# A change to a kernel

A Trainium2 kernel in Tile for eight cores. Each change is traced through the code before it is run; then its result is given, and at the end why.

## The inputs

From the reference program:

~~~python
kernel_name = 'mk_xattn_ffn_d1_seqx_r4_ec5ece'
~~~

The reference program's inputs, by name, type and shape, before any split over the cores:

~~~text
x: bfloat16 [8, 512, 256]
ctx_1024: bfloat16 [8, 1601, 256]
L0_xattn_Wq: bfloat16 [256, 256]
L0_xattn_bq: bfloat16 [256]
L0_xattn_Wk: bfloat16 [256, 256]
L0_xattn_bk: bfloat16 [256]
L0_xattn_Wv: bfloat16 [256, 256]
L0_xattn_bv: bfloat16 [256]
L0_xattn_Wo: bfloat16 [256, 256]
L0_xattn_bo: bfloat16 [256]
L0_ffn_w_gate: bfloat16 [704, 256]
L0_ffn_w_up: bfloat16 [704, 256]
L0_ffn_w_down: bfloat16 [256, 704]
~~~

## The kernel

This version passes the check below.

~~~python
from contextlib import ExitStack
import concourse.bass as bass
from concourse import mybir
from concourse.masks import make_identity
F32 = mybir.dt.float32
BF = mybir.dt.bfloat16
I32 = mybir.dt.int32
ALU = mybir.AluOpType
ACTF = mybir.ActivationFunctionType
AX = mybir.AxisListType
ALL = ("core_a", "core_b", "hbm")
B, S, D, SK, H, HD, FI = 8, 512, 256, 1601, 16, 16, 704
NT = 13
HORD = (0, 2, 4, 6, 1, 3, 5, 7)
GROUPS = [list(range(8))]
BIG = float(2**22)
SHRINK = 1.0 + 2.0**-20
def input_shard_spec():
    return {
        "x": (ALL, None, None),
        "ctx_1024": (ALL, None, None),
        "L0_ffn_w_gate": (ALL, None),
        "L0_ffn_w_up": (ALL, None),
        "L0_ffn_w_down": (ALL, None),
    }
def kernel(tc, ins, outs):
    nc = tc.nc
    with tc.sbuf_pool(name="const", bufs=1) as cp, tc.sbuf_pool(
        name="work", bufs=3
    ) as wp, tc.sbuf_pool(name="single", bufs=1) as lp, tc.sbuf_pool(name="pt", bufs=5) as ptp, tc.psum_pool(
        name="psA", bufs=1
    ) as psA, tc.tile_pool(
        name="dr", bufs=1, space=bass.MemoryType.DRAM
    ) as dp:
        _kernel(tc, nc, ins, outs, cp, lp, wp, ptp, psA, dp)
def _kernel(tc, nc, ins, outs, cp, lp, wp, ptp, psA, dp):
    x_d, ctx_d, out_d = ins["x"], ins["ctx_1024"], outs[0]
    ET = mybir.EngineType
    every = {ET.PE, ET.Activation, ET.DVE, ET.Pool}
    es = ExitStack()
    es.enter_context(tc.manual_schedule(engines=every))
    V, A, G, T = nc.vector, nc.scalar, nc.gpsimd, nc.tensor
    xs = cp.tile([128, 4, D], BF, name="xs")
    xsrc = x_d[0].rearrange("(t p) d -> p t d", p=128)
    wnat = {k: cp.tile([128, 2, D], BF, name="n" + k) for k in ("Wq", "Wk", "Wv", "Wo")}
    cx = cp.tile([128, 12, D], BF, name="cx")
    cxl = cp.tile([65, D], BF, name="cxl")
    csrc = ctx_d[0, 0:1536].rearrange("(p t) d -> p t d", t=12)
    bcol = cp.tile([128, 4, 2], BF, name="bcol")
    bo_b = cp.tile([128, D], BF, name="bo_b")
    wsh = cp.tile([128, 3, 11, 16], BF, name="wsh")
    def wload(eng, k):
        eng.dma_start(out=wnat[k][:], in_=ins["L0_xattn_" + k][:, :].rearrange("(b p) d -> p b d", p=128))
    def bload(i, k):
        nc.sync.dma_start(
            out=bcol[:, i], in_=ins["L0_xattn_" + k][:].rearrange("(b p) -> p b", p=128), allow_slow_non_contiguous=True
        )
    nc.sync.dma_start(out=xs[:, 0:2], in_=xsrc[:, 0:2])
    wload(A, "Wk")
    nc.sync.dma_start(out=cx[:, 0:4], in_=csrc[:, 0:4])
    wload(nc.sync, "Wq")
    bload(0, "bq")
    bload(1, "bk")
    wload(nc.sync, "Wv")
    nc.sync.dma_start(out=cx[:, 4:8], in_=csrc[:, 4:8])
    nc.sync.dma_start(out=cx[:, 8:12], in_=csrc[:, 8:12])
    nc.sync.dma_start(out=cxl[:], in_=ctx_d[0, 1536:1601])
    nc.sync.dma_start(out=xs[:, 2:4], in_=xsrc[:, 2:4])
    for i, k in enumerate(("w_gate", "w_up", "w_down")):
        nc.sync.dma_start(
            out=wsh[:, i], in_=ins["L0_ffn_" + k][:, :].flatten().rearrange("(p n c) -> p n c", p=128, c=16)
        )
    wload(nc.sync, "Wo")
    bload(2, "bv")
    nc.sync.dma_start(out=bo_b[:], in_=ins["L0_xattn_bo"][:].unsqueeze(0).to_broadcast([128, D]))
    warm = cp.tile([128, 1], F32, name="warm")
    mhalf = cp.tile([128, 4], F32, name="mhalf")
    G.memset(mhalf[:], -0.5)
    pows = cp.tile([128, 2], F32, name="pows")
    G.memset(pows[:, 0:1], -0.5)
    G.memset(pows[:, 1:2], 0.5)
    A.activation(out=warm[:], in_=mhalf[:, 0:1], func=ACTF.Exp)
    ident = cp.tile([128, 128], BF, name="ident")
    make_identity(nc, ident[:])
    pi = cp.tile([128, 1], I32, name="pi")
    G.iota(pi[:], pattern=[[0, 1]], base=0, channel_multiplier=1)
    vaug = cp.tile([128, NT, H, HD + 1], BF, name="vaug")
    V.tensor_scalar(out=pi[:], in0=pi[:], scalar1=16, scalar2=4, op0=ALU.bitwise_and, op1=ALU.logical_shift_right)
    msk = cp.tile([128, 2], F32, name="msk")
    V.tensor_copy(out=msk[:, 1:2], in_=pi[:])
    V.tensor_scalar(out=msk[:, 0:1], in0=msk[:, 1:2], scalar1=-1.0, scalar2=1.0, op0=ALU.mult, op1=ALU.add)
    bcf = cp.tile([128, 2, 2], F32, name="bcf")
    bqm = cp.tile([128, 2, 2], F32, name="bqm")
    def rstd(mv, n):
        ve = wp.tile([128, 2], F32, name="ve", tag="ve")
        r = wp.tile([128, 2], F32, name="rs", tag="rs")
        G.tensor_scalar(out=ve[:, :n], in0=mv[:, :n, 1], scalar1=1e-5, scalar2=1.0, op0=ALU.add, op1=ALU.mult)
        G.tensor_tensor(out=r[:, :n], in0=ve[:, :n], in1=mhalf[:, :n], op=ALU.pow)
        return r
    xn = cp.tile([128, 4, D], BF, name="xn")
    def ln1(t0):
        st = wp.tile([128, 2, 6], F32, name="st", tag="st")
        mv = wp.tile([128, 2, 2], F32, name="mv", tag="mv")
        for t in range(2):
            V.bn_stats(out=st[:, t], in_=xs[:, t0 + t])
        for t in range(2):
            V.bn_aggr(out=mv[:, t], in_=st[:, t])
        r1 = rstd(mv, 2)
        yield
        for t in range(2):
            V.tensor_scalar(
                out=xn[:, t0 + t], in0=xs[:, t0 + t], scalar1=mv[:, t, 0:1], scalar2=r1[:, t : t + 1], op0=ALU.subtract, op1=ALU.mult
            )
    def act_copy(out, in_):
        A.activation(out=out, in_=in_, func=ACTF.Copy)
    def dve_copy(out, in_):
        V.tensor_copy(out=out, in_=in_)
    wT = {k: cp.tile([128, 2, D], BF, name="T" + k) for k in wnat}
    xnT = cp.tile([128, 2, S], BF, name="xnT")
    qz = cp.tile([128, 2, 2, S], BF, name="qz")
    cT = cp.tile([128, 2, SK], BF, name="cT")
    kT = cp.tile([128, 2, SK], BF, name="kT")
    mstack = ExitStack()
    mpool = None
    def m_tile(shape, dt, name):
        return mpool.tile(shape, dt, name=name, tag="m")
    def wtrans(k, pt, copy):
        ps = pt([128, 2, 256], BF, "wtp")
        for ki in range(2):
            for ob in range(2):
                T.transpose(out=ps[:, ki, ob * 128 : ob * 128 + 128], in_=wnat[k][:, ob, ki * 128 : ki * 128 + 128], identity=ident[:])
        copy(wT[k][:], ps[:])
    def xtrans(t0, pt, copy):
        ps = pt([128, 2, 256], BF, "xtp")
        for ki in range(2):
            for t in range(2):
                T.transpose(out=ps[:, ki, t * 128 : t * 128 + 128], in_=xn[:, t0 + t, ki * 128 : ki * 128 + 128], identity=ident[:])
        copy(xnT[:, :, t0 * 128 : t0 * 128 + 256], ps[:])
    def qproj(b, q0, pt, split):
        ps = pt([128, 256], F32, "qps")
        for ki in range(2):
            T.matmul(ps[:], lhsT=wT["Wq"][:, ki, b * 128 : b * 128 + 128], rhs=xnT[:, ki, q0 : q0 + 256], start=ki == 0, stop=ki == 1)
        V.tensor_scalar(out=qz[:, b, 0, q0 : q0 + 256], in0=ps[:], scalar1=bcf[:, 0, b : b + 1], scalar2=msk[:, 0:1], op0=ALU.add, op1=ALU.mult)
        if split:
            A.activation(out=qz[:, b, 1, q0 : q0 + 256], in_=ps[:], func=ACTF.Identity, scale=msk[:, 1:2], bias=bqm[:, b, 1:2])
        else:
            V.tensor_scalar(out=qz[:, b, 1, q0 : q0 + 256], in0=ps[:], scalar1=bcf[:, 0, b : b + 1], scalar2=msk[:, 1:2], op0=ALU.add, op1=ALU.mult)
    def ctrans(c, pt, copies):
        n = 512 if c < 3 else 65
        o = c * 512
        ps = pt([128, 2, 512], BF, "ctp")
        for ki in range(2):
            for j in range(4 if c < 3 else 1):
                src = cx[:, 4 * c + j] if c < 3 else cxl[:]
                m = 128 if c < 3 else 65
                T.transpose(out=ps[:, ki, j * 128 : j * 128 + m], in_=src[:, ki * 128 : ki * 128 + 128], identity=ident[:m, :m])
        if len(copies) == 1:
            copies[0](cT[:, :, o : o + n], ps[:, :, :n])
        else:
            for ki in range(2):
                copies[ki](cT[:, ki, o : o + n], ps[:, ki, :n])
    def kproj(c, b, pt, act):
        n = 512 if c < 3 else 65
        o = c * 512
        ps = pt([128, 512], F32, "kps")
        for ki in range(2):
            T.matmul(ps[:, :n], lhsT=wT["Wk"][:, ki, b * 128 : b * 128 + 128], rhs=cT[:, ki, o : o + n], start=ki == 0, stop=ki == 1)
        if act:
            A.activation(out=kT[:, b, o : o + n], in_=ps[:, :n], func=ACTF.Identity, bias=bcf[:, 1, b : b + 1])
        else:
            V.tensor_scalar(out=kT[:, b, o : o + n], in0=ps[:, :n], scalar1=bcf[:, 1, b : b + 1], scalar2=None, op0=ALU.add)
    def vproj(t0, pt, copy):
        nj, m = (2, 128) if t0 < 12 else (1, 65)
        ps = pt([128, 2, H, HD], F32, "vps")
        for j in range(nj):
            kk = (t0 + j) * 128
            for ki in range(2):
                T.matmul(ps[:m, j], lhsT=cT[:, ki, kk : kk + m], rhs=wT["Wv"][:, ki], start=ki == 0, stop=ki == 1)
        copy(vaug[:m, t0 : t0 + nj, :, :HD], ps[:m, :nj])
    with tc.psum_pool(name="psP", bufs=6) as psP:
        def p_tile(shape, dt, name):
            return psP.tile(shape, dt, name=name, tag="p")
        ln = ln1(0)
        next(ln)
        G.memset(vaug[:, :, :, HD : HD + 1], 1.0)
        wtrans("Wk", p_tile, act_copy)
        ctrans(0, p_tile, (act_copy, dve_copy))
        wtrans("Wq", p_tile, act_copy)
        for _ in ln:
            pass
        V.tensor_copy(out=bcf[:], in_=bcol[:, 0:2])
        V.tensor_tensor(out=bqm[:], in0=bcf[:, 0].unsqueeze(2).to_broadcast([128, 2, 2]), in1=msk[:].unsqueeze(1).to_broadcast([128, 2, 2]), op=ALU.mult)
        kproj(0, 0, p_tile, True)
        xtrans(0, p_tile, dve_copy)
        qproj(0, 0, p_tile, True)
        wtrans("Wv", p_tile, dve_copy)
    def quant_steps(src, dst, nb, floor, tag, wp=wp):
        P = 128
        am = wp.tile([P, nb], F32, name="am", tag="am" + tag)
        sc = wp.tile([P, nb], F32, name="sc", tag="sc" + tag)
        rs = wp.tile([P, nb], F32, name="rq", tag="rq" + tag)
        t = wp.tile([P, nb, 16], F32, name="qt", tag="qt" + tag)
        M = wp.tile([P, nb, 16], F32, name="qM", tag="qM" + tag)
        V.tensor_reduce(out=am[:], in_=src, axis=AX.X, op=ALU.max, apply_absolute_value=True)
        V.tensor_scalar(out=sc[:], in0=am[:], scalar1=1.0 / 6.0, scalar2=floor, op0=ALU.mult, op1=ALU.max)
        V.tensor_scalar(out=rs[:], in0=sc[:], scalar1=SHRINK, scalar2=None, op0=ALU.mult)
        yield
        V.reciprocal(out=rs[:], in_=rs[:])
        V.tensor_tensor(out=t[:], in0=src, in1=rs[:].unsqueeze(2).to_broadcast([P, nb, 16]), op=ALU.mult)
        yield
        V.tensor_scalar(out=M[:].bitcast(I32), in0=t[:].bitcast(I32), scalar1=0x7FFFFFFF, scalar2=None, op0=ALU.bitwise_and)
        V.tensor_scalar(out=M[:], in0=M[:], scalar1=1.0, scalar2=BIG, op0=ALU.max, op1=ALU.mult)
        G.tensor_tensor(out=t[:], in0=t[:], in1=M[:], op=ALU.add)
        G.tensor_tensor(out=t[:], in0=t[:], in1=M[:], op=ALU.subtract)
        G.tensor_tensor(out=dst, in0=t[:], in1=sc[:].unsqueeze(2).to_broadcast([P, nb, 16]), op=ALU.mult)
    def quant(*args):
        for _ in quant_steps(*args):
            pass
    gT = cp.tile([128, 2, 2, FI], BF, name="gT")
    dT = cp.tile([128, 6, D], BF, name="dT")
    gn = [cp.tile([128, 6, D], BF, name="gn%d" % k) for k in range(2)]
    dn = cp.tile([128, 2, FI], BF, name="dn")
    wq_s = cp.tile([128, 528], BF, name="wq_s")
    def weights_gather():
        wall = cp.tile([128, 8, 528], BF, name="wall")
        with tc.collective(replica_groups=GROUPS, shared_outs=[wall[:]], sems=1) as cc:
            inc = cc.remote_dma_broadcast_einops(wall[:], wq_s[:], remote_sem=cc.sems[0], repeat="R p f -> S p R f")
            cc.wait_inc(cc.sems[0], inc, acquire=[wall[:]])
        wd = dp.tile([3, 8, 128, 176], BF, name="wd")
        for k in range(3):
            nc.sync.dma_start(out=wd[k].rearrange("r p f -> p r f"), in_=wall[:, :, k * 176 : k * 176 + 176])
        wfl = wd[:].rearrange("k r p f -> k (r p f)")
        for k in range(2):
            gsrc = wfl[k].rearrange("(o d) -> o d", d=D)
            nc.sync.dma_start(out=gn[k][:, 0:5], in_=gsrc[0:640].rearrange("(t p) d -> p t d", p=128))
            nc.sync.dma_start(out=gn[k][0:64, 5], in_=gsrc[640:704])
        nc.sync.dma_start(out=dn[:], in_=wfl[2].rearrange("(b p i) -> p b i", b=2, p=128))
    def gtrans(k, ki, hh):
        ps = m_tile([128, 384], BF, "gtp")
        n = 384 if hh == 0 else 320
        for t in range(3):
            m = min(128, n - t * 128)
            T.transpose(out=ps[:, t * 128 : t * 128 + m], in_=gn[k][:m, 3 * hh + t, ki * 128 : ki * 128 + 128], identity=ident[:m, :m])
        V.tensor_copy(out=gT[:, ki, k, 384 * hh : 384 * hh + n], in_=ps[:, :n])
    def dtrans(hh):
        ps = m_tile([128, 2, D], BF, "dtp")
        for j in range(2):
            t = 2 * hh + j
            m = 128 if t < 5 else 64
            for b in range(2):
                T.transpose(out=ps[:m, j, b * 128 : b * 128 + 128], in_=dn[:, b, t * 128 : t * 128 + m], identity=ident[:])
        if hh < 2:
            V.tensor_copy(out=dT[:, 2 * hh : 2 * hh + 2], in_=ps[:])
        else:
            V.tensor_copy(out=dT[:, 4], in_=ps[:, 0])
            V.tensor_copy(out=dT[:64, 5], in_=ps[:64, 1])
    crow = cp.tile([128, D], F32, name="crow_sb")
    xr = cp.tile([128, 4, D], F32, name="xr")
    def const_row():
        ps = m_tile([128, D], F32, "crow")
        for ki in range(2):
            T.matmul(ps[:], lhsT=bcol[:, 2, ki : ki + 1].to_broadcast([128, 128]), rhs=wT["Wo"][:, ki], start=ki == 0, stop=ki == 1)
        V.tensor_tensor(out=crow[:], in0=ps[:], in1=bo_b[:], op=ALU.add)
        for t in range(4):
            G.tensor_tensor(out=xr[:, t], in0=xs[:, t], in1=crow[:], op=ALU.add)
    def rest():
        mt, dc = m_tile, dve_copy
        vproj(0, mt, dc)
        yield
        vproj(2, mt, dc)
        yield
        wqs = quant_steps(wsh[:].rearrange("p k n c -> p (k n) c"), wq_s[:].rearrange("p (n c) -> p n c", c=16), 33, 1e-12, "w", lp)
        for c in (1, 2, 3):
            ctrans(c, mt, (dc,))
            yield
            kproj(c, 0, mt, False)
            if c == 1:
                next(wqs)
            yield
            vproj(4 * c, mt, dc)
            if c == 1:
                next(wqs)
            yield
            if c < 3:
                vproj(4 * c + 2, mt, dc)
                if c == 1:
                    for _ in wqs:
                        pass
                    weights_gather()
                yield
        qproj(1, 0, mt, False)
        yield
        ln = ln1(2)
        next(ln)
        for c in range(4):
            kproj(c, 1, mt, False)
            if c == 2:
                for _ in ln:
                    pass
            yield
        xtrans(2, mt, dc)
        yield
        qproj(0, 256, mt, False)
        yield
        qproj(1, 256, mt, False)
        yield
        wtrans("Wo", mt, dc)
        yield
        const_row()
        yield
        for k in range(2):
            for ki in range(2):
                gtrans(k, ki, 0)
                yield
                gtrans(k, ki, 1)
                yield
        for hh in range(3):
            dtrans(hh)
            yield
    def gather(qt, y):
        ev = cp.tile([128, 8, D], BF, name="every%d" % qt)
        with tc.collective(replica_groups=GROUPS, shared_outs=[ev[:]], sems=1) as cc:
            inc = cc.remote_dma_broadcast_einops(ev[:], y[:], remote_sem=cc.sems[0], repeat="R p f -> S p R f")
            cc.wait_inc(cc.sems[0], inc, acquire=[ev[:]])
        nc.sync.dma_start(out=out_d[:, qt * 128 : qt * 128 + 128, :].rearrange("r p d -> p r d"), in_=ev[:])
    def ffn(qt, O, lag=5):
        def transp(src, o, n):
            ps = m_tile([128, n, 128], BF, "ftp")
            w = src.shape[1] - 128 * (n - 1)
            for i in range(n):
                m = 128 if i < n - 1 else w
                T.transpose(out=ps[:m, i], in_=src[:, i * 128 : i * 128 + m], identity=ident[:])
            if w == 128:
                V.tensor_copy(out=o, in_=ps[:])
            else:
                V.tensor_copy(out=o[:, : n - 1], in_=ps[:, : n - 1])
                V.tensor_copy(out=o[:w, n - 1], in_=ps[:w, n - 1])
        oT = wp.tile([128, 2, 128], BF, name="oT", tag="oT")
        transp(O, oT[:], 2)
        yield
        ps = m_tile([128, D], F32, "aps")
        for ki in range(2):
            T.matmul(ps[:], lhsT=oT[:, ki], rhs=wT["Wo"][:, ki], start=ki == 0, stop=ki == 1)
        x2 = wp.tile([128, D], F32, name="x2", tag="x2")
        V.tensor_tensor(out=x2[:], in0=ps[:], in1=xr[:, qt], op=ALU.add)
        st = wp.tile([128, 6], F32, name="st2", tag="st2")
        mv = wp.tile([128, 1, 2], F32, name="mv2", tag="mv2")
        V.bn_stats(out=st[:], in_=x2[:])
        V.bn_aggr(out=mv[:, 0], in_=st[:])
        r = rstd(mv, 1)
        yield
        xm = wp.tile([128, 16, 16], F32, name="xm", tag="xm")
        V.tensor_scalar(out=xm[:].rearrange("p a b -> p (a b)"), in0=x2[:], scalar1=mv[:, 0, 0:1], scalar2=r[:, 0:1], op0=ALU.subtract, op1=ALU.mult)
        xq = wp.tile([128, D], BF, name="xq", tag="xq")
        quant(xm[:], xq[:].rearrange("p (a b) -> p a b", b=16), 16, 1e-12, "x")
        for _ in range(4):
            yield
        xT = wp.tile([128, 2, 128], BF, name="xT", tag="xT")
        transp(xq, xT[:], 2)
        yield
        hq = wp.tile([128, FI], BF, name="hq", tag="hq")
        cw = FI // 4
        for o in (0, 2 * cw):
            g_s = wp.tile([128, 2 * cw], F32, name="g_s", tag="g_s")
            a_s = wp.tile([128, 2 * cw], F32, name="a_s", tag="a_s")
            for c in (0, cw):
                ps = m_tile([128, 2, 256], F32, "gu")
                for k in range(2):
                    for ki in range(2):
                        T.matmul(ps[:, k, :cw], lhsT=xT[:, ki], rhs=gT[:, ki, k, o + c : o + c + cw], start=ki == 0 and k == 0, stop=ki == 1, skip_group_check=True)
                V.tensor_copy(out=g_s[:, c : c + cw], in_=ps[:, 0, :cw])
                V.tensor_tensor(out=a_s[:, c : c + cw], in0=g_s[:, c : c + cw], in1=ps[:, 1, :cw], op=ALU.mult)
                yield
            h2 = wp.tile([128, 22, 16], F32, name="h2", tag="h2")
            A.activation(out=g_s[:], in_=g_s[:], func=ACTF.Tanh, scale=0.5)
            V.scalar_tensor_tensor(out=h2[:].rearrange("p a b -> p (a b)"), in0=g_s[:], scalar=1.0, in1=a_s[:], op0=ALU.add, op1=ALU.mult)
            quant(h2[:], hq[:, o : o + 2 * cw].rearrange("p (a b) -> p a b", b=16), 22, 2e-12, "h")
        for _ in range(lag):
            yield
        hT = wp.tile([128, 6, 128], BF, name="hT", tag="hT")
        transp(hq[:, 0:384], hT[:, 0:3], 3)
        yield
        transp(hq[:, 384:704], hT[:, 3:6], 3)
        yield
        ps = m_tile([128, D], F32, "dps")
        for t in range(6):
            m = 128 if t < 5 else 64
            T.matmul(ps[:], lhsT=hT[:m, t], rhs=dT[:m, t], start=t == 0, stop=t == 5)
        y = wp.tile([128, D], BF, name="y", tag="y")
        V.scalar_tensor_tensor(out=y[:], in0=ps[:], scalar=0.5, in1=x2[:], op0=ALU.mult, op1=ALU.add)
        gather(qt, y)
    def make_groups():
        out = []
        for ci, (q0, n) in enumerate(((0, 256), (256, 128), (384, 128))):
            per = 512 // n
            for b in range(2):
                banks = []
                for c in range(3):
                    for hs in (HORD[:4], HORD[4:]):
                        for t0 in range(4 * c, 4 * c + 4, per):
                            for h in hs:
                                banks.append([(h, t0 + j, j * n) for j in range(per)])
                gs = [(banks[i : i + 3], 128, 512) for i in range(0, len(banks), 3)]
                tl = [[(2 * k, 12, 0), (2 * k + 1, 12, n)] for k in range(4)]
                gs += [(tl[0:2], 65, 2 * n), (tl[2:4], 65, 2 * n)]
                for i, g in enumerate(gs):
                    out.append((ci, q0, n, b, i == 0, i == len(gs) - 1) + g)
        return out
    pools = ExitStack()
    psS = pools.enter_context(tc.psum_pool(name="psS", bufs=2))
    mpool = mstack.enter_context(tc.psum_pool(name="psM", bufs=1))
    groups = make_groups()
    pts = {}
    Os = {}
    acc = None
    def emit_qk(i):
        ci, q0, n, b, first, last, banks, rows, w = groups[i]
        sp = psS.tile([128, 3, 512], F32, name="S", tag="S")
        pt = ptp.tile([128, 3, 512], BF, name="P", tag="P")
        for bi, bank in enumerate(banks):
            for h, t, col in bank:
                r = 32 * (h // 2)
                T.matmul(
                    sp[:rows, bi, col : col + n],
                    lhsT=kT[r : r + 32, b, t * 128 : t * 128 + rows],
                    rhs=qz[r : r + 32, b, h % 2, q0 : q0 + n],
                    start=True,
                    stop=True,
                    tile_position=(r, 0),
                    skip_group_check=True,
                )
        nb = len(banks)
        A.activation(out=pt[:rows, :nb, :w], in_=sp[:rows, :nb, :w], func=ACTF.Exp, scale=0.25)
        pts[i] = pt
    def emit_av(i):
        nonlocal acc
        ci, q0, n, b, first, last, banks, rows, w = groups[i]
        nq = n // 128
        pt = pts.pop(i)
        if first:
            acc = psA.tile([128, nq, 8, HD + 1], F32, name="acc", tag="acc")
        st = first
        for bi, bank in enumerate(banks):
            for h, t, col in bank:
                for q in range(nq):
                    T.matmul(
                        acc[:, q, h],
                        lhsT=pt[:rows, bi, col + q * 128 : col + q * 128 + 128],
                        rhs=vaug[:rows, t, b * 8 + h],
                        start=st,
                        stop=t == 12,
                        skip_group_check=True,
                    )
                    st = False
        if last:
            if b == 0:
                Os[ci] = wp.tile([128, nq, D], BF, name="O", tag="O%d" % ci)
            rec = wp.tile([128, nq, 8], F32, name="rec", tag="rec%d" % nq)
            V.reciprocal(out=rec[:], in_=acc[:, :, :, HD])
            V.tensor_tensor(
                out=Os[ci][:, :, b * 128 : b * 128 + 128].rearrange("p q (h d) -> p q h d", d=HD),
                in0=acc[:, :, :, :HD],
                in1=rec[:].unsqueeze(3).to_broadcast([128, nq, 8, HD]),
                op=ALU.mult,
            )
            return b == 1
        return False
    def ffn_tail(qt, O):
        def bank(tag, shape=(128, 2, 256)):
            return psT.tile(list(shape), F32, name="t" + tag, tag=tag)
        A.activation(out=warm[:], in_=O[:, 128:129], func=ACTF.Silu)
        def transp(src, dst, tag, w):
            ps = bank(tag, (128, 2, 128))
            for i in range(2):
                wi = min(128, w - 128 * i)
                T.matmul(ps[:wi, i], lhsT=src[:, i * 128 : i * 128 + wi], rhs=ident[:], start=i == 0, stop=True, skip_group_check=True)
            return ps
        oT = lp.tile([128, 2, 128], BF, name="oTl")
        ps = transp(O, oT, "a", 256)
        V.tensor_copy(out=oT[:], in_=ps[:])
        ps = bank("b", (128, D))
        for ki in range(2):
            T.matmul(ps[:], lhsT=oT[:, ki], rhs=wT["Wo"][:, ki], start=ki == 0, stop=ki == 1)
        x2 = lp.tile([128, D], F32, name="x2l")
        V.tensor_tensor(out=x2[:], in0=ps[:], in1=xr[:, qt], op=ALU.add)
        st = lp.tile([128, 6], F32, name="stl")
        mv = lp.tile([128, 2], F32, name="mvl")
        V.bn_stats(out=st[:], in_=x2[:])
        V.bn_aggr(out=mv[:], in_=st[:])
        xc = lp.tile([128, 16, 16], F32, name="xc")
        V.tensor_scalar(out=xc[:].rearrange("p a b -> p (a b)"), in0=x2[:], scalar1=mv[:, 0:1], scalar2=None, op0=ALU.subtract)
        ve = lp.tile([128, 1], F32, name="vel")
        r = lp.tile([128, 2], F32, name="rl")
        G.tensor_scalar(out=ve[:], in0=mv[:, 1:2], scalar1=1e-5, scalar2=SHRINK * SHRINK, op0=ALU.add, op1=ALU.mult)
        G.tensor_tensor(out=r[:], in0=ve[:].to_broadcast([128, 2]), in1=pows[:], op=ALU.pow)
        def quant2(src, dst, nb, tag, late, r):
            am = lp.tile([128, nb], F32, name="am" + tag)
            sc = lp.tile([128, nb], F32, name="sc" + tag)
            rs = lp.tile([128, nb], F32, name="rq" + tag)
            t = lp.tile([128, nb, 16], F32, name="qt" + tag)
            M = lp.tile([128, nb, 16], F32, name="qM" + tag)
            full = [128, nb, 16]
            V.tensor_reduce(out=am[:], in_=src, axis=AX.X, op=ALU.max, apply_absolute_value=True)
            if r is None:
                V.tensor_scalar(out=sc[:], in0=am[:], scalar1=-1.0 / 6.0, scalar2=-1e-12, op0=ALU.mult, op1=ALU.min)
                V.tensor_scalar(out=rs[:], in0=sc[:], scalar1=-SHRINK, scalar2=None, op0=ALU.mult)
            else:
                V.tensor_scalar(out=am[:], in0=am[:], scalar1=-SHRINK / 6.0, scalar2=None, op0=ALU.mult)
                V.tensor_scalar(out=sc[:], in0=am[:], scalar1=r[:, 0:1], scalar2=-1e-12, op0=ALU.mult, op1=ALU.min)
                V.tensor_scalar(out=rs[:], in0=sc[:], scalar1=r[:, 1:2], scalar2=-1.0, op0=ALU.mult, op1=ALU.mult)
            V.reciprocal(out=rs[:], in_=rs[:])
            E = V if late else G
            E.tensor_tensor(out=t[:], in0=src, in1=rs[:].unsqueeze(2).to_broadcast(full), op=ALU.mult)
            A.activation(out=M[:], in_=t[:], func=ACTF.Abs, scale=BIG)
            yield
            V.scalar_tensor_tensor(out=t[:], in0=M[:], scalar=BIG, in1=t[:], op0=ALU.max, op1=ALU.add)
            V.scalar_tensor_tensor(out=t[:], in0=M[:], scalar=BIG, in1=t[:], op0=ALU.max, op1=ALU.subtract)
            E.tensor_tensor(out=dst, in0=t[:], in1=sc[:].unsqueeze(2).to_broadcast(full), op=ALU.mult)
        xq = lp.tile([128, D], BF, name="xql")
        for _ in quant2(xc[:], xq[:].rearrange("p (a b) -> p a b", b=16), 16, "xl", True, r):
            pass
        xT = lp.tile([128, 2, 128], BF, name="xTl")
        ps = transp(xq, xT, "c", 256)
        V.tensor_copy(out=xT[:], in_=ps[:])
        cws = (256, 256, 192)
        hs, hqs = [], []
        for c in range(3):
            o, cw = c * 256, cws[c]
            gu = bank("g%d" % c)
            for k in range(2):
                for ki in range(2):
                    T.matmul(gu[:, k, :cw], lhsT=xT[:, ki], rhs=gT[:, ki, k, o : o + cw], start=ki == 0 and k == 0, stop=ki == 1, skip_group_check=True)
            s = lp.tile([128, cw], F32, name="sl%d" % c)
            A.activation(out=s[:], in_=gu[:, 0, :cw], func=ACTF.Silu)
            h = lp.tile([128, cw // 16, 16], F32, name="hl%d" % c)
            V.tensor_tensor(out=h[:].rearrange("p a b -> p (a b)"), in0=s[:], in1=gu[:, 1, :cw], op=ALU.mult)
            hs.append(h)
            hqs.append(lp.tile([128, cw], BF, name="hql%d" % c))
        def hidden(c):
            g = quant2(hs[c][:], hqs[c][:].rearrange("p (a b) -> p a b", b=16), cws[c] // 16, "hl%d" % c, c == 2, None)
            next(g)
            return g
        dps = bank("d", (128, D))
        def down(c):
            hT = lp.tile([128, 2, 128], BF, name="hTl%d" % c)
            ps = transp(hqs[c], hT, "abc"[c], cws[c])
            if c < 2:
                act_copy(hT[:], ps[:])
            else:
                act_copy(hT[:, 0], ps[:, 0])
                V.tensor_copy(out=hT[:64, 1], in_=ps[:64, 1])
            for j in range(2):
                m = 128 if c < 2 or j == 0 else 64
                T.matmul(dps[:], lhsT=hT[:m, j], rhs=dT[:m, 2 * c + j], start=c == 0 and j == 0, stop=c == 2 and j == 1)
        g0 = hidden(0)
        g1 = hidden(1)
        for _ in g0:
            pass
        g2 = hidden(2)
        for _ in g1:
            pass
        down(0)
        for _ in g2:
            pass
        down(1)
        down(2)
        y = lp.tile([128, D], BF, name="yl")
        V.tensor_tensor(out=y[:], in0=dps[:], in1=x2[:], op=ALU.add)
        gather(qt, y)
    front, back = [], [rest()]
    def run_side(gens):
        while gens:
            try:
                next(gens[0])
                return
            except StopIteration:
                gens.pop(0)
    def delayed(n, gen):
        for _ in range(n):
            yield
        yield from gen
    emit_qk(0)
    emit_qk(1)
    run_side(back)
    run_side(back)
    queue = [0, 1]
    for i in range(2, len(groups) + 2):
        if i == 37:
            es.close()
            es.enter_context(tc.manual_schedule(engines={ET.PE, ET.Activation}))
        run_side(front)
        if i < len(groups):
            emit_qk(i)
            queue.append(i)
        k = 1 if len(queue) <= 3 else 2
        if queue and groups[queue[0]][4] and queue[0] > 0 and len(queue) == 3 and i < len(groups):
            k = 0
        for _ in range(k):
            if queue:
                j = queue.pop(0)
                if emit_av(j):
                    ci = groups[j][0]
                    if ci == 0:
                        front.append(ffn(0, Os[0][:, 0]))
                        back.append(delayed(7, ffn(1, Os[0][:, 1])))
                    elif ci == 1:
                        front.append(ffn(2, Os[1][:, 0], 4))
        run_side(back)
    while queue:
        emit_av(queue.pop(0))
    while front or back:
        run_side(front)
        run_side(back)
    es.close()
    mstack.close()
    pools.close()
    with tc.psum_pool(name="psT", bufs=1) as psT, tc.manual_schedule(engines={ET.PE, ET.Activation, ET.Pool}):
        ffn_tail(3, Os[2][:, 0])
~~~

## The check

Each version is built for the chip and then run in the instruction-level simulator with its race detector on. The run must end, and the outputs must be finite and agree with the reference within bounds. A version can fail by a data race, a semaphore race, a deadlock, NaN or inf, wrong values, a read of memory that it has not written, or a refusal by the build. The simulator fills memory that was never written with NaN and refuses most reads of bytes that still belong to an earlier tile. Tile gives a tile its slot at its first write; tiles of one tag take their slots in the order in which the code first writes them, while other ready work may be reordered; a deadlock over slots is found when the kernel is built.

## Change 1, to the kernel above

~~~diff
--- before.py
+++ after.py
@@ -145,38 +145,40 @@
             A.activation(out=qz[:, b, 1, q0 : q0 + 256], in_=ps[:], func=ACTF.Identity, scale=msk[:, 1:2], bias=bqm[:, b, 1:2])
         else:
             V.tensor_scalar(out=qz[:, b, 1, q0 : q0 + 256], in0=ps[:], scalar1=bcf[:, 0, b : b + 1], scalar2=msk[:, 1:2], op0=ALU.add, op1=ALU.mult)
-    def ctrans(c, pt, copies):
-        n = 512 if c < 3 else 65
-        o = c * 512
-        ps = pt([128, 2, 512], BF, "ctp")
-        for ki in range(2):
-            for j in range(4 if c < 3 else 1):
-                src = cx[:, 4 * c + j] if c < 3 else cxl[:]
-                m = 128 if c < 3 else 65
+    def ctrans(t0, pt, copies):
+        nj, m = (2, 128) if t0 < 12 else (1, 65)
+        n = (nj - 1) * 128 + m
+        ps = pt([128, 2, 256], BF, "ctp")
+        for ki in range(2):
+            for j in range(nj):
+                src = cx[:, t0 + j] if t0 < 12 else cxl[:]
                 T.transpose(out=ps[:, ki, j * 128 : j * 128 + m], in_=src[:, ki * 128 : ki * 128 + 128], identity=ident[:m, :m])
+        o = t0 * 128
         if len(copies) == 1:
             copies[0](cT[:, :, o : o + n], ps[:, :, :n])
         else:
             for ki in range(2):
                 copies[ki](cT[:, ki, o : o + n], ps[:, ki, :n])
-    def kproj(c, b, pt, act):
-        n = 512 if c < 3 else 65
-        o = c * 512
-        ps = pt([128, 512], F32, "kps")
+    def kproj(t0, b, pt, act):
+        n = 256 if t0 < 12 else 65
+        o = t0 * 128
+        ps = pt([128, 256], F32, "kps")
         for ki in range(2):
             T.matmul(ps[:, :n], lhsT=wT["Wk"][:, ki, b * 128 : b * 128 + 128], rhs=cT[:, ki, o : o + n], start=ki == 0, stop=ki == 1)
         if act:
             A.activation(out=kT[:, b, o : o + n], in_=ps[:, :n], func=ACTF.Identity, bias=bcf[:, 1, b : b + 1])
         else:
             V.tensor_scalar(out=kT[:, b, o : o + n], in0=ps[:, :n], scalar1=bcf[:, 1, b : b + 1], scalar2=None, op0=ALU.add)
-    def vproj(t0, pt, copy):
+    def vproj(t0, b, pt, copy):
         nj, m = (2, 128) if t0 < 12 else (1, 65)
-        ps = pt([128, 2, H, HD], F32, "vps")
+        ps = pt([128, 2, 8, HD], F32, "vps")
         for j in range(nj):
             kk = (t0 + j) * 128
             for ki in range(2):
-                T.matmul(ps[:m, j], lhsT=cT[:, ki, kk : kk + m], rhs=wT["Wv"][:, ki], start=ki == 0, stop=ki == 1)
-        copy(vaug[:m, t0 : t0 + nj, :, :HD], ps[:m, :nj])
+                T.matmul(
+                    ps[:m, j], lhsT=cT[:, ki, kk : kk + m], rhs=wT["Wv"][:, ki, b * 128 : b * 128 + 128], start=ki == 0 and j == 0, stop=ki == 1, skip_group_check=True
+                )
+        copy(vaug[:m, t0 : t0 + nj, b * 8 : b * 8 + 8, :HD], ps[:m, :nj])
     with tc.psum_pool(name="psP", bufs=6) as psP:
         def p_tile(shape, dt, name):
             return psP.tile(shape, dt, name=name, tag="p")
@@ -184,13 +186,15 @@
         next(ln)
         G.memset(vaug[:, :, :, HD : HD + 1], 1.0)
         wtrans("Wk", p_tile, act_copy)
-        ctrans(0, p_tile, (act_copy, dve_copy))
+        ctrans(0, p_tile, (act_copy,))
+        ctrans(2, p_tile, (dve_copy,))
         wtrans("Wq", p_tile, act_copy)
         for _ in ln:
             pass
         V.tensor_copy(out=bcf[:], in_=bcol[:, 0:2])
         V.tensor_tensor(out=bqm[:], in0=bcf[:, 0].unsqueeze(2).to_broadcast([128, 2, 2]), in1=msk[:].unsqueeze(1).to_broadcast([128, 2, 2]), op=ALU.mult)
         kproj(0, 0, p_tile, True)
+        kproj(2, 0, p_tile, True)
         xtrans(0, p_tile, dve_copy)
         qproj(0, 0, p_tile, True)
         wtrans("Wv", p_tile, dve_copy)
@@ -265,57 +269,50 @@
             G.tensor_tensor(out=xr[:, t], in0=xs[:, t], in1=crow[:], op=ALU.add)
     def rest():
         mt, dc = m_tile, dve_copy
-        vproj(0, mt, dc)
-        yield
-        vproj(2, mt, dc)
-        yield
         wqs = quant_steps(wsh[:].rearrange("p k n c -> p (k n) c"), wq_s[:].rearrange("p (n c) -> p n c", c=16), 33, 1e-12, "w", lp)
-        for c in (1, 2, 3):
-            ctrans(c, mt, (dc,))
-            yield
-            kproj(c, 0, mt, False)
-            if c == 1:
-                next(wqs)
-            yield
-            vproj(4 * c, mt, dc)
-            if c == 1:
-                next(wqs)
-            yield
-            if c < 3:
-                vproj(4 * c + 2, mt, dc)
-                if c == 1:
-                    for _ in wqs:
-                        pass
-                    weights_gather()
-                yield
-        qproj(1, 0, mt, False)
-        yield
         ln = ln1(2)
-        next(ln)
-        for c in range(4):
-            kproj(c, 1, mt, False)
-            if c == 2:
-                for _ in ln:
-                    pass
-            yield
-        xtrans(2, mt, dc)
-        yield
-        qproj(0, 256, mt, False)
-        yield
-        qproj(1, 256, mt, False)
-        yield
-        wtrans("Wo", mt, dc)
-        yield
-        const_row()
-        yield
-        for k in range(2):
-            for ki in range(2):
-                gtrans(k, ki, 0)
-                yield
-                gtrans(k, ki, 1)
-                yield
-        for hh in range(3):
-            dtrans(hh)
+        stages = [
+            lambda: vproj(0, 0, mt, dc),
+            lambda: vproj(2, 0, mt, dc),
+            lambda: ctrans(4, mt, (dc,)),
+            lambda: ctrans(6, mt, (dc,)),
+            lambda: kproj(4, 0, mt, False),
+            lambda: (kproj(6, 0, mt, False), next(wqs)),
+            lambda: (vproj(4, 0, mt, dc), next(wqs)),
+            lambda: (vproj(6, 0, mt, dc), next(wqs, None)),
+            lambda: (ctrans(8, mt, (dc,)), weights_gather()),
+            lambda: ctrans(10, mt, (dc,)),
+            lambda: kproj(8, 0, mt, False),
+            lambda: kproj(10, 0, mt, False),
+            lambda: vproj(8, 0, mt, dc),
+            lambda: vproj(10, 0, mt, dc),
+            lambda: (ctrans(12, mt, (dc,)), next(ln)),
+            lambda: kproj(12, 0, mt, False),
+            lambda: (vproj(12, 0, mt, dc), next(ln, None)),
+            lambda: qproj(1, 0, mt, False),
+            lambda: kproj(0, 1, mt, False),
+            lambda: kproj(2, 1, mt, False),
+            lambda: vproj(0, 1, mt, dc),
+            lambda: vproj(2, 1, mt, dc),
+            lambda: kproj(4, 1, mt, False),
+            lambda: kproj(6, 1, mt, False),
+            lambda: vproj(4, 1, mt, dc),
+            lambda: vproj(6, 1, mt, dc),
+            lambda: kproj(8, 1, mt, False),
+            lambda: kproj(10, 1, mt, False),
+            lambda: vproj(8, 1, mt, dc),
+            lambda: vproj(10, 1, mt, dc),
+            lambda: (kproj(12, 1, mt, False), vproj(12, 1, mt, dc)),
+            lambda: xtrans(2, mt, dc),
+            lambda: qproj(0, 256, mt, False),
+            lambda: qproj(1, 256, mt, False),
+            lambda: wtrans("Wo", mt, dc),
+            lambda: const_row(),
+        ]
+        stages += [(lambda k=k, ki=ki, hh=hh: gtrans(k, ki, hh)) for k in range(2) for ki in range(2) for hh in range(2)]
+        stages += [(lambda hh=hh: dtrans(hh)) for hh in range(3)]
+        for f in stages:
+            f()
             yield
     def gather(qt, y):
         ev = cp.tile([128, 8, D], BF, name="every%d" % qt)
@@ -386,6 +383,8 @@
         for t in range(6):
             m = 128 if t < 5 else 64
             T.matmul(ps[:], lhsT=hT[:m, t], rhs=dT[:m, t], start=t == 0, stop=t == 5)
+            if t == 2 and qt == 2:
+                yield
         y = wp.tile([128, D], BF, name="y", tag="y")
         V.scalar_tensor_tensor(out=y[:], in0=ps[:], scalar=0.5, in1=x2[:], op0=ALU.mult, op1=ALU.add)
         gather(qt, y)
@@ -575,20 +574,18 @@
                 return
             except StopIteration:
                 gens.pop(0)
-    def delayed(n, gen):
-        for _ in range(n):
-            yield
-        yield from gen
     emit_qk(0)
     emit_qk(1)
-    run_side(back)
-    run_side(back)
+    for _ in range(3):
+        run_side(back)
     queue = [0, 1]
     for i in range(2, len(groups) + 2):
         if i == 37:
             es.close()
             es.enter_context(tc.manual_schedule(engines={ET.PE, ET.Activation}))
-        run_side(front)
+        short = i < len(groups) and groups[i][8] < 512
+        if not (short and groups[i][5]):
+            run_side(front)
         if i < len(groups):
             emit_qk(i)
             queue.append(i)
@@ -602,10 +599,11 @@
                     ci = groups[j][0]
                     if ci == 0:
                         front.append(ffn(0, Os[0][:, 0]))
-                        back.append(delayed(7, ffn(1, Os[0][:, 1])))
+                        back.append(ffn(1, Os[0][:, 1]))
                     elif ci == 1:
                         front.append(ffn(2, Os[1][:, 0], 4))
-        run_side(back)
+        if not (short and not groups[i][5]):
+            run_side(back)
     while queue:
         emit_av(queue.pop(0))
     while front or back:
~~~

### Trace

**Step 1. Hunks in order.**
- `ctrans`: keyed by tile `t0`; tile "ctp" shrinks to `[128, 2, 256]` BF; writes `cT` columns from `t0*128`.
- `kproj`: 256 columns per call, tile "kps" `[128, 256]` F32; writes `kT`.
- `vproj`: gains `b`; does 8 heads; start flag is now `ki == 0 and j == 0`; writes `vaug[..., b*8:b*8+8, :HD]`.
- psP block: two `ctrans` and two `kproj` calls; tag "p", 6 slots.
- `rest`: a list of 47 stages using tag "m", one slot.
- `ffn`: a yield in the middle of the "dps" accumulation when `qt == 2`.
- Main loop: three initial back calls, `delayed` removed, front or back skipped on short tail groups.

**Step 2. `ctrans` indices.** At t0=0, `n` = 128+128 = 256 and o=0. At t0=6, sources are `cx[:, 6]` and `cx[:, 7]`, with o=768. At t0=12, nj=1, m=65, n=65, o=1536 and the source is `cxl`. The ranges end at 1601 = SK. The tile is 1 KiB. The 65-wide transpose has an odd count; the Trainium skill's PSUM page says the half-word after the last element is zeroed. That is column 65, which `ps[:, :, :n]` does not read, and ki=1 begins at column 256. The indices agree.

**Step 3. `kproj`.** t0=0,2,...,10 cover 256 columns each up to 1536, and t0=12 covers 65. The "kps" tile is 1 KiB, with start at ki=0 and an add at ki=1. Together the calls fill `kT[:, b]`, provided each t0 is called for both b.

**Step 4. `vproj` accumulation.** Does j=1 accumulate onto stale PSUM, since its ki=0 has no start? j=0, ki=0 has start and clears the whole 2 KiB bank's bits on the written quadrants; the skill's PSUM page states that region. j=0 then sets bits only on columns 0-127. j=1 writes columns 128-255, finds clear bits, overwrites at ki=0 and adds at ki=1. Both j use m=128, so the quadrants match. At t0=12 only j=0 exists. `wT["Wv"][:, ki, b*128 : b*128+128]` holds heads b*8 to b*8+7, which `emit_av` reads as `vaug[:rows, t, b * 8 + h]`. Values are right.

**Step 5. psP slots.** Nine "p" tiles are taken: Wk, ctp0, ctp2, Wq, kps0, kps2, xtp, qps, Wv. The seventh needs a released slot, such as the first's, freed by the `act_copy` of Wk, which precedes it in code; the eighth and ninth need two more, such as those of ctp0 and ctp2, freed by earlier copies. Each release lies earlier in code than its waiter, so no cycle. `bcf` is written before the first `kproj`.

**Step 6. Stage numbering.** Stages: 1-2 vproj 0,2; 3-4 ctrans 4,6; 5-6 kproj 4,6; 7-8 vproj 4,6; 9-10 ctrans 8,10; 11-12 kproj 8,10; 13-14 vproj 8,10; 15 ctrans 12; 16 kproj 12; 17 vproj 12; 18 qproj(1,0); 19-20 kproj 0,2 for b=1; 21-22 vproj 0,2; 23-24 kproj 4,6; 25-26 vproj 4,6; 27-28 kproj 8,10; 29-30 vproj 8,10; 31 both of 12; 32 xtrans; 33-34 qproj at 256; 35 Wo; 36 `const_row`; 37-44 `gtrans`; 45-47 `dtrans`. Three run before the loop and one at the end of each trip, so at `emit_qk(i)` stages up to i+1 are written.

**Step 7. Is `kT` read before its write?** For ci=0 there are 48 banks per b, three per group: 16 groups plus 2 tails, 18 in all. Banks 16-19 use t=4,5, 20-23 use 6,7, 32-35 use 8,9, and 36-39 use 10,11.
- Group 5 first needs t=4: stage 5, 6 done. Group 6: stage 6, 7 done.
- Group 10 (banks 30-32) first needs t=8: stage 11, exactly 11 done.
- Group 12: stage 12, 13 done. Group 16: stage 16, 17 done.
- Group 18 (b=1) needs stages 18 and 19: exactly 19 done. Group 19 needs stage 20: exactly 20.
- Group 23: stage 23, 24 done; group 28: 27, 29 done; group 34: 31, 35 done.
- Group 36 needs `qz` at 256: stage 33, 37 done.
Every read follows its write in code.

**Step 8. Is `vaug` read early?** `emit_av(j)` normally runs at trip j+2, with j+3 stages done. Group 5 needs stage 7, 8 done; 6 needs 8, 9 done; 10 needs 13, exactly 13; 12 needs 14, 15 done; 16 needs 17, 19 done. At trip 20 the queue is [18,19,20] and k=0; trip 21 runs 18 and 19 with 22 done. Group 19 needs stage 22: exactly met. Group 23 needs 25, 26 done; 24 needs 26, 27 done; 28 needs 29, 31 done; 34 needs 31. No unwritten V is read.

**Step 9. Generators.** `wqs` yields twice: stages 6 and 7 reach the yields and stage 8's `next(wqs, None)` finishes it, so `wq_s` is written before `weights_gather()` in stage 9. `ln` yields once: stage 15 reaches it, stage 17 finishes, and `xn` precedes stage 32. Loop lambdas bind `k`, `ki`, `hh` by defaults. `groups[i][8]` is `w` and `[5]` is `last`; `short` is False at i≥76, so no index overruns.

**Step 10. Skips.** ci=0 tails have w=512, so nothing is skipped there. Back is skipped at 44, 54, 64, 74; front at 45, 55, 65, 75. Stage 45 runs at trip 43, 46 at 45, 47 at 46. `ffn(0)` starts at trip 38, when Wo and `xr` exist. Its advance 7 is at trip 44 and advance 8, the first `gT` use, at 46; `gT` ended at trip 42. `dT` ended at 46, and its first use is at 58.

**Step 11. The split "dps".** The slot of tag "m" is single. If another "m" tile were written on the in-order PE between t=2 and t=3, it would wait for a slot that only later PE work frees: a hang. Is `ffn(1)` alive then? Back: `rest` ends at 47, where `ffn(1)` takes advance 1; 47-53 give 1-7, 55-63 give 8-16, 65 gives 17, 66 gives 18, 67 finishes. Front: `ffn(0)` takes 1-7 at 38-44, 8-16 at 46-54, 17 at 56, 18 at 57, and finishes at 58. `ffn(2)`, appended at trip 57 by `emit_av(55)`, takes advance 1 at 58, 2-7 at 59-64, 8-16 at 66-74, 17 at 76 and 18 at 77. With lag 4, advance 18 is the yield after t=2. Back has been empty since 67; between the halves only `emit_av(75)` issues PE work, into psA. Advance 19 comes from the drain loop `while front or back`. The bank is undisturbed, so the sum survives.

**Step 12. Other slots.** Stage 31 takes two "m" tiles in turn; the first is read by its DVE op before the second in code. At most two `ffn` generators live at once, against three work slots for `x2`, `hq`, `xT`. P tiles peak at four of five. PSUM is 6+1+1 banks.

**Step 13. Weighing.** No fault was found. The riskiest accesses are the zero-margin reads (groups 10, 18 and 19, and `emit_av` of 10 and 19) and the split "dps". The former are closed by `for _ in range(3): run_side(back)`; the latter by `ffn(1)` ending at trip 67, ten trips before the split. The forecast is a pass.

Verdict before the run: it passes the check (chance of passing: 90 in 100).

### Result

The version passed the check.

## Why change 1 passed

A near version deadlocked:

~~~text
concourse.bass_interp.DeadlockException: Deadlock detected!
Tile gu_2029 (needed by I-2030, InstMatmult from kernel.py::367) is waiting for a slot of tag 'm' of pool 'psM' (bufs=1); all of that tag's slots are held by dps_2010.
If the tiles on a line above must be live at the same time, raise bufs= for their tag or give some of them another tag.
Core 0, ins I-2031, InstMatmult from kernel.py::367 deadlocked waiting for instruction I-2030, InstMatmult from kernel.py::367 to start in instruction I-2031
Core 0, ins I-2032, InstMatmult from kernel.py::367 deadlocked waiting for instruction I-2031, InstMatmult from kernel.py::367 to start in instruction I-2032
[cut]
~~~

From that version to this one:

~~~diff
--- before.py
+++ after.py
@@ -384,5 +384,5 @@
             m = 128 if t < 5 else 64
             T.matmul(ps[:], lhsT=hT[:m, t], rhs=dT[:m, t], start=t == 0, stop=t == 5)
-            if t == 2:
+            if t == 2 and qt == 2:
                 yield
         y = wp.tile([128, D], BF, name="y", tag="y")
~~~

The change adds a yield inside the "dps" accumulation, and "dps" lives in tag "m" of `psM`, which has `bufs=1`. From the first three matmuls until the last op on "dps" has run, no other side work may take an "m" tile. PE is listed in `manual_schedule`, so its instructions stay in code order; the message agrees, since I-2031 waits for I-2030 to start. An "m" matmul written between the halves would wait for a slot that only later PE matmuls can free.

`if t == 2 and qt == 2:` keeps the split where nothing intervenes. `ffn(2)` reaches it on its advance 18, at trip 77. `ffn(1)` finished at trip 67, so `back` is empty, and only `emit_av(75)`, which writes `acc` in `psA`, comes before the drain loop's advance 19.

The near version split every `ffn`. By hand count, `ffn(0)` pauses at trip 58, and in that same trip `back` takes `ffn(1)` to advance 11, its fourth "gu". The message names this clash of tiles: a "gu" tile waits while `dps_2010` holds the slot. That the pair is `ffn(0)` and `ffn(1)` at trip 58 is likely, since the message does not name the generators. In that version `ffn(0)` would finish only at trip 59, where `ffn(2)` would take its first advance, so `ffn(1)`'s own split at trip 67 would also meet `ffn(2)`'s second "gu" at 68 (not run). The rule comes from the message and from `bufs=1` in the code.

On a chip. No chip run of this version is shown, and a pass in the simulator leaves that open.

The trace in hindsight. Step 11 decided it: it named the single "m" slot, posed the hang that the near version shows, and closed it with `ffn(1)` ending at trip 67 and the split at 77. On recount the stage numbers (47), the advances, the skipped trips and the zero-margin reads of groups 10, 18 and 19 all hold. The pass settles, for the simulator, the `kT` and `vaug` orders and the `vproj` accumulation with one start per bank. PE order rested on reading `manual_schedule` as keeping code order, whose definition is not printed; the near version's message supports that reading.

To carry over. When a yield is placed inside a PSUM accumulation whose tag has one slot, count the advances of every interleaved generator and check that none takes a tile of that tag between the halves on a PE kept in code order.
